# A change to a kernel

A Trainium2 kernel in raw Bass. Each change is traced through the code before it is run; then its result is given, and at the end why.

## The inputs

From the reference program:

~~~python
kernel_name = 'mk_xattn_ffn_d1_seqx_r8_2c93f0'
~~~

The reference program's inputs, by name, type and shape:

~~~text
x: float32 [16, 128, 256]
ctx_512: float32 [16, 128, 64]
L0_xattn_Wc: float32 [256, 256]
L0_xattn_bc: float32 [256]
L0_ffn_W1: float32 [1024, 256]
L0_ffn_b1: float32 [1024]
L0_ffn_W2: float32 [256, 1024]
L0_ffn_b2: float32 [256]
L0_ffn_s_act1: float32 [1]
L0_ffn_s_act2: float32 [1]
~~~

## The kernel

This version passes the check below. Parts that the changes do not touch are left out, as marked.

~~~python
import concourse.bass as bass
from concourse import mybir
from contextlib import ExitStack
def xattn_ffn(nc, x, ctx_512, Wc, bc, W1, b1, W2, b2, s_act1, s_act2, out):
    f32, bf16 = mybir.dt.float32, mybir.dt.bfloat16
    RMAX = bass.bass_isa.ReduceOp.max
    ALU, ACT, AX = mybir.AluOpType, mybir.ActivationFunctionType, mybir.AxisListType
    NB, S, D = x.shape
    DK = ctx_512.shape[2]
    F = W1.shape[0]
    H, G = 16, 4
    HD = D // H
    HG = H // G
    NH = H + G
    W = D + DK
    COMBO = 6
    KR = COMBO * HD
    KM = KR + 2
    DH = D // 128
    NF = F // 128
    AR = 2
    RING = 4
    LAST = 4
    NG = 4
    BG = NB // NG
    TG = BG * S
    EPS = 1e-5
    MAGIC = 1.5 * 2.0 ** 23
    QMAX, QMIN, UMAX = 7.0, -8.0, 15.0
    IMAX = 2.0 ** 22
    es = ExitStack()
    with es:
        def sb(name, shape, dt):
            return es.enter_context(nc.sbuf_tensor(name, shape, dt))
        def sem(name):
            return es.enter_context(nc.semaphore(name))
        X = sb("X", [S, NB, D], f32)
        QK = sb("QK", [S, NB + 1, W], f32)
        X1 = sb("X1", [S, NB, D], f32)
        Y = sb("Y", [S, NB, D], bf16)
        PARTS = sb("PARTS", [S, 2, NH, COMBO, HD], bf16)
        REST = sb("REST", [S, 2, W], f32)
        QS = sb("QS", [KM, RING, H, S], bf16)
        KS = sb("KS", [KM, RING, G, S], bf16)
        NMAX = sb("NMAX", [S, 2, H], f32)
        NMP = sb("NMP", [S, 2, 2 * H], bf16)
        NMT = sb("NMT", [2 * H, 2, S], bf16)
        V1 = sb("V1", [S, 2, G, 32], f32)
        PR = sb("PR", [S, 2, G, HG * S], f32)
        OT = sb("OT", [128, HG * S], f32)
        RSUM = sb("RSUM", [S, H], f32)
        ON = sb("ON", [S, G, HG, HD], f32)
        ONT = sb("ONT", [128, DH, S], f32)
# ... lines 54 to 58 left out
        ST2 = sb("ST2", [S, RING, 6], f32)
        MV2 = sb("MV2", [S, RING, 2], f32)
        VE2 = sb("VE2", [S, RING], f32)
        RS2 = sb("RS2", [S, RING], f32)
        RQ2 = sb("RQ2", [S, RING], f32)
        YA = sb("YA", [S, 2, D], f32)
        YB = sb("YB", [S, 2, D], f32)
        HALF = sb("HALF", [S, NB], f32)
        IDF = sb("IDF", [128, 128], f32)
        IDB = sb("IDB", [128, 128], bf16)
        MAG = sb("MAG", [128, 1], f32)
        BC = sb("BC", [S, D], f32)
        B12 = sb("B12", [128, NF + D], f32)
        SA = sb("SA", [128, 2], f32)
        SC = sb("SC", [128, 16], f32)
        WCR = sb("WCR", [128, DH, D], f32)
        WCT = sb("WCT", [128, DH, D], f32)
# ... lines 76 to 81 left out
        YT = sb("YT", [128, 2, DH, TG], bf16)
        HF = sb("HF", [128, 2, TG], f32)
        HM = sb("HM", [128, 2, TG], f32)
        HQ = sb("HQ", [128, 2, NF, TG], bf16)
        OUT = sb("OUT", [S, 2, BG, D], f32)
        TB = sb("TB", [128, NF + D], f32)
        AMAX = sb("AMAX", [128, 2], f32)
        EPST = sb("EPST", [128, 1], f32)
        WARM = sb("WARM", [128, 1], f32)
        def bank(name):
            return es.enter_context(nc.psum_tensor(name, [128, 512], f32))
        P_MAX = [bank("P_MAX0"), bank("P_MAX1")]
        P_EXP = [bank("P_EXP0"), bank("P_EXP1")]
        P_QT = bank("P_QT")
        P_KT = bank("P_KT")
        P_AT = bank("P_AT")
        P_PJ = bank("P_PJ")
        P_W = [P_PJ, P_QT, P_QT, P_KT]
        P_H = [P_MAX[0], P_MAX[1], P_KT]
        P_O = [P_AT, P_PJ]
        P_YT = P_QT
        def as_bf16(t):
            return t[:, :].bitcast(bf16)
# ... lines 105 to 112 left out
        xb_done, v1_done = sem("xb_done"), sem("v1_done")
        qt_done, qs0_done, qs1_done = sem("qt_done"), sem("qs0_done"), sem("qs1_done")
        kt_done, ks_done = sem("kt_done"), sem("ks_done")
        smax_done, max_done, nmp1_done, nmp2_done = sem("smax_done"), sem("max_done"), sem("nmp1_done"), sem("nmp2_done")
        nmt_done, nmts_done = sem("nmt_done"), sem("nmts_done")
        nm_row = [sem("nm_row0"), sem("nm_row1")]
        sexp_done, exp_done, at_done, ats_done = sem("sexp_done"), sem("exp_done"), sem("at_done"), sem("ats_done")
        back_done, rsum_done, on_done, ont_done, onts_done = (sem(n) for n in ("back_done", "rsum_done", "on_done", "ont_done", "onts_done"))
        proj_done, x1_done, st2_done, mv2_done = sem("proj_done"), sem("x1_done"), sem("st2_done"), sem("mv2_done")
        ve2_done, rs2_done, rq2_done = sem("ve2_done"), sem("rs2_done"), sem("rq2_done")
        ya_done, yb_done, y_done = sem("ya_done"), sem("yb_done"), sem("y_done")
        wct_done, wcts_done = sem("wct_done"), sem("wcts_done")
        amax_done, amaxall_done, scales = sem("amax_done"), sem("amaxall_done"), sem("scales")
        wm_done, wq_done, wt_done, wts_done = sem("wm_done"), sem("wq_done"), sem("wt_done"), sem("wts_done")
        x1b_done, warm_done = sem("x1b_done"), sem("warm_done")
        yt_done, yts_done, h_done, relu_done, hm_done, hq_done = (sem(n) for n in ("yt_done", "yts_done", "h_done", "relu_done", "hm_done", "hq_done"))
        o_done, res_done = sem("o_done"), sem("res_done")
        out_sent = [sem("out_sent0"), sem("out_sent1")]
        AHEAD = {NB + 1: ((), (), (0, 1)), NB + 2: ((2,), (), (3, 4)), NB + 3: ((5,), (6,), (7,))}
        CH = [(0, 1), (1, 4), (4, 8), (8, 12), (12, 16)]
        CC = [(0, 4), (4, 16)]
        AMX, RMX, SW, SS, RSS, CH_, RSA1, RSA2 = 0, 2, 4, 6, 8, 10, 11, 12
        QH, KH = slice(0, H), slice(H, NH)
        QSLOTS = {1: (QH, slice(0, 3)), 2: (QH, slice(3, 5)), 3: (QH, slice(5, 6))}
        KSLOTS = {1: (KH, slice(1, 6, 2)), 2: (KH, slice(0, 5, 4)), 3: (KH, slice(2, 3))}
        def static(b):
            return isinstance(b, int)
        def there(b, first=0, last=NB - 1):
            return not static(b) or first <= b <= last
        def wait(eng, s, value):
            if not static(value) or value > 0:
                eng.wait_ge(s, value)
        def pipeline(eng, step, head=None):
            head = head or (lambda it, u: None)
            for it in range(LAST):
                head(it, it)
                step(it, it)
            head(LAST, 0)
            with eng.Fori(LAST // RING, NB // RING) as k:
                for u in range(RING):
                    step(k * RING + u, u)
                    head(k * RING + u + 1, (u + 1) % RING)
            for it in range(NB, NB + LAST):
                step(it, it % RING)
                head(it + 1, (it + 1) % RING)
        def nm_rows(it, u, lag):
            return (it - u) * 16 + 32 * ((u - lag) // 2 + 1)
# ... lines 160 to 162 left out
            def load_x(c):
                a, b = CH[c]
                sp.dma_start(X[:, a:b, :], x[a:b].rearrange("b s d -> s b d")).then_inc(x_in[c], 16)
            def load_ctx(c):
                a, b = CC[c]
                sp.dma_start(QK[:, a:b, D:W], ctx_512[a:b].rearrange("b s d -> s b d")).then_inc(ctx_in[c], 16)
# ... lines 169 to 184 left out
            def step(it, u):
                b, r = it - 2, (u - 2) % RING
                if there(b):
                    sp.wait_ge(nmts_done, b + 1)
                    for part in range(2):
                        sp.dma_start(QS[KR + part:KR + part + 1, r, :, :],
                                     NMT[part * H:part * H + H, r % 2, :]).then_inc(nm_row[r % 2], 16)
# ... lines 192 to 199 left out
        def _(pool):
# ... lines 201 to 209 left out
            def rstd1(c):
                a, b = CH[c]
                pool.wait_ge(mv1_done, b)
                pool.tensor_scalar(VE1[:, a:b], MV1[:, a:b, 1], EPS, float(HD), ALU.add, ALU.mult).then_inc(ve1_done, 1)
                pool.wait_ge(ve1_done, c + 1)
                pool.tensor_tensor(RS1[:, a:b], VE1[:, a:b], HALF[:, a:b], ALU.pow).then_inc(rs1_done, 1)
            def norm1(c):
                a, b = CH[c]
                pool.tensor_scalar(NM1[:, a:b], MV1[:, a:b, 0], -1.0, 0.0, ALU.mult, ALU.add).then_inc(nm1_done, 1)
                pool.wait_ge(nm1_done, c - 1)
                pool.wait_ge(rs1_done, c + 1)
                pool.wait_ge(q_done, a)
                for i in range(a, b):
                    pool.tensor_scalar(QK[:, i, 0:D], X[:, i, :], NM1[:, i:i + 1], RS1[:, i:i + 1],
                                       ALU.add, ALU.mult).then_inc(q_done, 1)
            rstd1(0)
            pool.memset(V1[:, :, :, HD:32], 0.0).then_inc(zeroed, 1)
            pool.wait_ge(zeroed, 5)
            pool.memset(V1[:, :, :, HD:HD + 1], 1.0).then_inc(v1_done, 1)
            def rest(b, r):
                pool.wait_ge(part1_done, 2 * (b + 1))
                wait(pool, part3_done, 2 * (b - 1))
                pool.tensor_tensor(REST[:, r % 2, :].rearrange("p (h d) -> p h d", d=HD),
                                   QK[:, b, :].rearrange("p (h d) -> p h d", d=HD),
                                   PARTS[:, r % 2, :, 1, :], ALU.subtract).then_inc(rest_done, 1)
            def part3(b, r):
                pool.wait_ge(part2_done, 2 * (b + 1))
                rest_ = REST[:, r % 2, :].rearrange("p (h d) -> p h d", d=HD)
                for hs, slot in QSLOTS[3], KSLOTS[3]:
                    pool.tensor_tensor(PARTS[:, r % 2, hs, slot, :], rest_[:, hs, :].unsqueeze(2), PARTS[:, r % 2, hs, 4:5, :],
                                       ALU.subtract).then_inc(part3_done, 1)
            rest(0, 0)
            rstd1(1)
            part3(0, 0)
            pool.wait_ge(bc_in, 16)
            def step(it, u):
                if there(it + 1, 0, NB):
                    rest(it + 1, (u + 1) % RING)
                if there(it):
                    pool.wait_ge(q_done, it + 1)
                    pool.tensor_tensor(X[:, it, :], X[:, it, :], BC[:, :], ALU.add).then_inc(xb_done, 1)
                if there(it - 2):
                    b, r = it - 2, (u - 2) % RING
                    wait(pool, at_done, b - 1)
                    pool.wait_ge(ctx_in[0 if static(b) and b < CC[0][1] else 1], 16)
                    pool.tensor_copy(V1[:, r % 2, :, 0:HD],
                                     QK[:, b, D:W].rearrange("p (g d) -> p g d", g=G)).then_inc(v1_done, 1)
                if there(it + 1, 0, NB):
                    part3(it + 1, (u + 1) % RING)
                if there(it - 4):
                    b, r = it - 4, (u - 4) % RING
                    pool.wait_ge(mv2_done, b + 1)
                    pool.tensor_tensor(VE2[:, r:r + 1], MV2[:, r, 1:2], EPST[:, :], ALU.add).then_inc(ve2_done, 1)
                    pool.wait_ge(ve2_done, b + 1)
                    pool.tensor_tensor(RS2[:, r:r + 1], VE2[:, r:r + 1], HALF[:, 0:1], ALU.pow).then_inc(rs2_done, 1)
                    if static(b) and b == 0:
                        pool.wait_ge(scales, 1)
                    pool.wait_ge(rs2_done, b + 1)
                    pool.tensor_tensor(RQ2[:, r:r + 1], RS2[:, r:r + 1], SC[:, RSA1:RSA1 + 1], ALU.mult).then_inc(rq2_done, 1)
                if static(it) and it + 2 < len(CH):
                    rstd1(it + 2)
                    norm1(it + 2)
                if static(it) and it == AR - 1:
                    pool.wait_ge(amax_done, 2)
                    pool.partition_all_reduce(AMAX[:, :], SC[:, AMX:AMX + 2], 128, RMAX).then_inc(amaxall_done, 2)
            pipeline(pool, step)
            pool.wait_ge(scales, 16)
            for b in range(NB):
                pool.wait_ge(y_done, b + 1)
                pool.tensor_tensor(X1[:, b, :], X1[:, b, :], B12[:, NF:], ALU.add).then_inc(x1b_done, 1)
        @block.vector
        def _(dve):
            vec = nc.vector
            vec.memset(KS[KR:KM, :, :, :], 1.0).then_inc(ones_done, 1)
            def stats1(c):
                a, b = CH[c]
                dve.wait_ge(x_in[c], 16)
                for i in range(a, b):
                    vec.bn_stats(ST1[:, i, :], X[:, i, :]).then_inc(st1_done, 1)
                for i in range(a, b):
                    dve.wait_ge(st1_done, i + 1)
                    vec.bn_aggr(MV1[:, i, :], ST1[:, i, :]).then_inc(mv1_done, 1)
            def norm1(c):
                a, b = CH[c]
                dve.wait_ge(rs1_done, c + 1)
                for i in range(a, b):
                    vec.tensor_scalar(QK[:, i, 0:D], X[:, i, :], MV1[:, i, 0:1], RS1[:, i:i + 1],
                                      ALU.subtract, ALU.mult).then_inc(q_done, 1)
            def small(ins, n):
                ins.then_inc(scales, 1)
                dve.wait_ge(scales, n)
            stats1(0)
            norm1(0)
            stats1(1)
            norm1(1)
            def row_max(b, r, g):
                i = b * HG + g
                dve.wait_ge(smax_done, i + 1)
                if g == 0:
                    wait(dve, nmp2_done, b - 1)
                vec.tensor_reduce(NMAX[:, r % 2, g * HG:(g + 1) * HG],
                                  P_MAX[g % 2][:, :].rearrange("p (h t) -> p h t", t=S),
                                  AX.X, ALU.max, negate=True).then_inc(max_done, 1)
            def head(it, u):
                if there(it - 4):
                    b = it - 4
                    dve.wait_ge(back_done, b + 1)
                    back = P_AT[:, :].rearrange("p (h g e) -> p h g e", h=HG, g=G)
                    vec.reciprocal(RSUM[:, :].rearrange("p (h g) -> p h g", h=HG), back[:, :, :, HD]).then_inc(rsum_done, 1)
                    dve.wait_ge(rsum_done, b + 1)
                    wait(dve, ont_done, b)
                    vec.tensor_tensor(ON[:, :, :, :].rearrange("p g h d -> p h g d"), back[:, :, :, 0:HD],
                                      RSUM[:, :].rearrange("p (h g) -> p h g", h=HG).unsqueeze(3).to_broadcast([S, HG, G, HD]),
                                      ALU.mult).then_inc(on_done, 1)
                if there(it - 5) and not (static(it) and it == LAST):
                    b, r = it - 5, (u - 5) % RING
                    dve.wait_ge(rq2_done, b + 1)
                    wait(dve, yb_done, b)
                    vec.tensor_scalar(YA[:, r % 2, :], X1[:, b, :], MV2[:, r, 0:1], RQ2[:, r:r + 1],
                                      ALU.subtract, ALU.mult).then_inc(ya_done, 1)
                    dve.wait_ge(ya_done, b + 1)
                    wait(dve, y_done, b)
                    vec.tensor_scalar(YB[:, r % 2, :], YA[:, r % 2, :], QMAX, QMIN, ALU.min, ALU.max).then_inc(yb_done, 1)
                    dve.wait_ge(yb_done, b + 1)
                    vec.tensor_scalar(Y[:, b, :], YB[:, r % 2, :], MAGIC, MAGIC, ALU.add, ALU.subtract).then_inc(y_done, 1)
            def step(it, u):
                if there(it):
                    r = u % RING
                    dve.wait_ge(qt_done, 2 * it + 1)
                    wait(dve, sexp_done, G * (it - RING + 1))
                    vec.tensor_copy(QS[0:KR, r, 0:H // 2, :],
                                    as_bf16(P_QT)[0:KR, :].rearrange("p (h s) -> p h s", s=S)).then_inc(qs0_done, 1)
                if there(it - 1):
                    for g in (0, 1):
                        row_max(it - 1, (u - 1) % RING, g)
                if there(it):
                    dve.wait_ge(kt_done, it + 1)
                    wait(dve, sexp_done, G * (it - RING + 1))
                    vec.tensor_copy(KS[0:KR, r, :, :], as_bf16(P_KT)[0:KR, 0:G * S].rearrange("p (g t) -> p g t", t=S)).then_inc(ks_done, 1)
                if there(it - 1):
                    row_max(it - 1, (u - 1) % RING, 2)
                if there(it - 4):
                    b, r = it - 4, (u - 4) % RING
                    dve.wait_ge(proj_done, b + 1)
                    dve.wait_ge(xb_done, b + 1)
                    vec.tensor_tensor(X1[:, b, :], P_PJ[:, D:2 * D], X[:, b, :], ALU.add).then_inc(x1_done, 1)
                if there(it - 1):
                    b1_, r1 = it - 1, (u - 1) % RING
                    row_max(b1_, r1, 3)
                    if there(it - 4):
                        dve.wait_ge(x1_done, b + 1)
                    dve.wait_ge(max_done, HG * (b1_ + 1))
                    wait(dve, nmt_done, b1_ - 1)
                    vec.tensor_copy(NMP[:, r1 % 2, 0:H], NMAX[:, r1 % 2, :]).then_inc(nmp1_done, 1)
                if there(it - 4):
                    if not there(it - 1):
                        dve.wait_ge(x1_done, b + 1)
                    vec.bn_stats(ST2[:, r, :], X1[:, b, :]).then_inc(st2_done, 1)
                if there(it - 1):
                    if there(it - 4):
                        dve.wait_ge(st2_done, b + 1)
                    dve.wait_ge(nmp1_done, b1_ + 1)
                    vec.tensor_tensor(NMP[:, r1 % 2, H:2 * H], NMAX[:, r1 % 2, :], NMP[:, r1 % 2, 0:H],
                                      ALU.subtract).then_inc(nmp2_done, 1)
                if there(it - 4):
                    if not there(it - 1):
                        dve.wait_ge(st2_done, b + 1)
                    vec.bn_aggr(MV2[:, r, :], ST2[:, r, :]).then_inc(mv2_done, 1)
                if static(it):
                    if it == 0:
                        dve.wait_ge(sa_in, 32)
# ... lines 381 to 389 left out
                    if it == 1:
                        dve.wait_ge(wct_done, 1)
                        vec.tensor_copy(WCT[:, :, :], P_PJ[:, :].rearrange("p (j n) -> p j n", j=DH)).then_inc(wcts_done, 1)
                    if it == 3:
                        dve.wait_ge(q_done, NB)
                        vec.memset(QK[:, NB, :], 0.0).then_inc(q_done, 1)
                        w_int(0)
                        w_out(0)
                    if it == NB + 1:
                        w_out(1)
                    for f in sum(AHEAD.get(it, ()), ()):
                        quantise(0, f)
                if static(it) and it == NB:
                    scales_and_biases()
                    w_int(1)
            def w_int(w):
                dve.wait_ge(wm_done, w + 1)
                src, dst = ((W1R, W1Q), (W2R, W2Q))[w]
                vec.tensor_scalar(dst[:, :, :], src[:, :, :], MAGIC, 1.0, ALU.subtract, ALU.mult).then_inc(wq_done, 1)
            def w_out(w):
                for j in range(2):
                    i = 2 * w + j
                    dve.wait_ge(wt_done, i + 1)
                    src = as_bf16(P_W[i])[:, :]
                    if w == 0:
                        vec.tensor_copy(W1T[:, j, :], src).then_inc(wts_done, 1)
                    else:
                        vec.tensor_copy(W2T[:, j * NF // 2:(j + 1) * NF // 2, :],
                                        src.rearrange("p (f k) -> p f k", k=D)).then_inc(wts_done, 1)
            def inverse_scales():
                dve.wait_ge(amaxall_done, 2)
                small(vec.reciprocal(SC[:, RMX:RMX + 2], AMAX[:, :]), 2)
                small(vec.tensor_scalar(SC[:, RMX:RMX + 2], SC[:, RMX:RMX + 2], QMAX, 1.0, ALU.mult, ALU.mult), 3)
            def scales_and_biases():
                small(vec.tensor_scalar(SC[:, SW:SW + 2], AMAX[:, :], 1.0 / QMAX, 1.0, ALU.mult, ALU.mult), 4)
                small(vec.tensor_tensor(SC[:, SS:SS + 2], SA[:, :], SC[:, SW:SW + 2], ALU.mult), 5)
                vec.tensor_tensor(SC[:, CH_:CH_ + 1], SC[:, SS:SS + 1], SC[:, RSA2:RSA2 + 1], ALU.mult).then_inc(scales, 1)
                small(vec.reciprocal(SC[:, RSS:RSS + 2], SC[:, SS:SS + 2]), 7)
                dve.wait_ge(bias_in, 32)
                vec.tensor_scalar(B12[:, 0:NF], B12[:, 0:NF], SC[:, RSS:RSS + 1], 1.0, ALU.mult, ALU.mult).then_inc(scales, 1)
                small(vec.tensor_scalar(B12[:, NF:], B12[:, NF:], SC[:, RSS + 1:RSS + 2], 1.0, ALU.mult, ALU.mult), 9)
                small(vec.tensor_scalar(TB[:, :], B12[:, :], IMAX, -IMAX, ALU.min, ALU.max), 10)
                small(vec.tensor_tensor(B12[:, :], B12[:, :], TB[:, :], ALU.subtract), 11)
                small(vec.tensor_scalar(TB[:, :], TB[:, :], MAGIC, MAGIC, ALU.add, ALU.subtract), 12)
                small(vec.tensor_tensor(B12[:, :], B12[:, :], TB[:, :], ALU.add), 13)
                small(vec.tensor_scalar(B12[:, :], B12[:, :], 2.0 ** 31, -2.0 ** 31, ALU.min, ALU.max), 14)
                vec.tensor_scalar(B12[:, 0:NF], B12[:, 0:NF], SC[:, CH_:CH_ + 1], 1.0, ALU.mult, ALU.mult).then_inc(scales, 1)
                vec.tensor_scalar(B12[:, NF:], B12[:, NF:], SC[:, SS + 1:SS + 2], 1.0, ALU.mult, ALU.mult).then_inc(scales, 1)
            def quantise(n, f):
                i = n * NF + f
                dve.wait_ge(relu_done, i + 1)
                wait(dve, hq_done, i - 1)
                vec.tensor_scalar(HM[:, i % 2, :], HF[:, i % 2, :], UMAX, MAGIC, ALU.min, ALU.add).then_inc(hm_done, 1)
                dve.wait_ge(hm_done, i + 1)
                if f == 0:
                    wait(dve, o_done, BG * (n - 1))
                vec.tensor_scalar(HQ[:, n % 2, f, :], HM[:, i % 2, :], MAGIC, 1.0, ALU.subtract, ALU.mult).then_inc(hq_done, 1)
# ... lines 447 to 462 left out
        def _(act):
            sc = nc.scalar
            def part1(b, r):
                act.wait_ge(q_done, b + 1)
                act.wait_ge(ctx_in[0 if static(b) and b < CC[0][1] else 1], 16)
                wait(act, qt_done, 2 * (b - 1))
                wait(act, kt_done, b - 1)
                spread(QK[:, b, :], r, 1, part1_done)
            def spread(value, r, part, done):
                value = value.rearrange("p (h d) -> p h d", d=HD)
                for hs, slots in QSLOTS[part], KSLOTS[part]:
                    to = PARTS[:, r % 2, hs, slots, :]
                    sc.copy(to, value[:, hs, :].unsqueeze(2).to_broadcast(list(to.shape))).then_inc(done, 1)
            def part2(b, r):
                act.wait_ge(rest_done, b + 1)
                spread(REST[:, r % 2, :], r, 2, part2_done)
            def exps(b, r, gs):
                for g in gs:
                    act.wait_ge(sexp_done, G * b + g + 1)
                    if g == 0:
                        wait(act, at_done, b - 1)
                    sc.activation(PR[:, r % 2, g, :], P_EXP[g % 2][:, :], ACT.Exp).then_inc(exp_done, 1)
            act.wait_ge(consts_ready, 1)
            sc.activation(WARM[:, :], MAG[:, :], ACT.Exp, scale=0.0).then_inc(warm_done, 1)
            part1(0, 0)
            part2(0, 0)
            def step(it, u):
                if there(it - 4):
                    b = it - 4
                    act.wait_ge(at_done, b + 1)
                    wait(act, back_done, b)
                    sc.copy(OT[:, :], P_AT[:, :]).then_inc(ats_done, 1)
                if there(it - 3):
                    exps(it - 3, (u - 3) % RING, (0, 1))
                if there(it - 2):
                    b, r = it - 2, (u - 2) % RING
                    act.wait_ge(nmt_done, b + 1)
                    wait(act, nm_row[r % 2], nm_rows(it, u, 4))
                    sc.copy(NMT[:, r % 2, :], as_bf16(P_KT)[0:2 * H, 0:S]).then_inc(nmts_done, 1)
                if there(it + 1, 0, NB):
                    part1(it + 1, (u + 1) % RING)
                if static(it):
                    for f in AHEAD.get(it, [()] * 3)[0]:
                        relu(0, f)
                if there(it - 3):
                    exps(it - 3, (u - 3) % RING, (2, 3))
                if there(it - 4):
                    b = it - 4
                    act.wait_ge(ont_done, b + 1)
                    wait(act, proj_done, b)
                    sc.copy(ONT[:, :, :], P_PJ[:, 0:D].rearrange("p (j s) -> p j s", j=DH)).then_inc(onts_done, 1)
                if there(it + 1, 0, NB):
                    part2(it + 1, (u + 1) % RING)
                if there(it):
                    r = u % RING
                    act.wait_ge(qt_done, 2 * it + 2)
                    wait(act, sexp_done, G * (it - RING + 1))
                    sc.copy(QS[0:KR, r, H // 2:H, :],
                            as_bf16(P_QT)[0:KR, :].rearrange("p (h s) -> p h s", s=S)).then_inc(qs1_done, 1)
                if static(it) and it in (AR, NB):
                    w = int(it == NB)
                    act.wait_ge(scales, 3)
                    t = (W1R, W2R)[w]
                    sc.activation(t[:, :, :], t[:, :, :], ACT.Identity, bias=MAG[:, 0:1],
                                  scale=SC[:, RMX + w:RMX + w + 1]).then_inc(wm_done, 1)
                if static(it) and it == NB:
                    turned(0)
                if static(it):
                    for f in sum(AHEAD.get(it, [()] * 3)[1:], ()):
                        relu(0, f)
            def turned(n):
                act.wait_ge(yt_done, n + 1)
                wait(act, h_done, NF * (n - 1))
                sc.copy(YT[:, n % 2, :, :], as_bf16(P_YT)[:, :].rearrange("p (j s) -> p j s", j=DH)).then_inc(yts_done, 1)
            def relu(n, f):
                i = n * NF + f
                act.wait_ge(h_done, i + 1)
                if i == 0:
                    act.wait_ge(scales, 16)
                wait(act, hm_done, i - 1)
                sc.activation(HF[:, i % 2, :], P_H[i % 3][:, :], ACT.Relu, bias=B12[:, f:f + 1],
                              scale=SC[:, CH_:CH_ + 1]).then_inc(relu_done, 1)
            pipeline(act, step)
            for n in range(NG):
# ... lines 547 to 552 left out
        def _(pe):
            mm, tr = nc.tensor.matmul, nc.tensor.transpose
            def q_turn(b, r, half):
                for j in range(H // 2):
                    last = tr(as_bf16(P_QT)[0:KR, j * S:(j + 1) * S],
                              PARTS[:, r % 2, half * (H // 2) + j, :, :].rearrange("p c d -> p (c d)"), IDB[:, :])
                last.then_inc(qt_done, 1)
            def k_turn(b, r):
                for g in range(G):
                    last = tr(as_bf16(P_KT)[0:KR, g * S:(g + 1) * S],
                              PARTS[:, r % 2, H + g, :, :].rearrange("p c d -> p (c d)"), IDB[:, :])
                last.then_inc(kt_done, 1)
            def scores_max(b, r, g):
                i = HG * b + g
                wait(pe, max_done, i - 1)
                for hh in range(HG):
                    last = mm(P_MAX[g % 2][:, hh * S:(hh + 1) * S], QS[0:KR, r, g * HG + hh, :], KS[0:KR, r, g, :],
                              start=True, stop=True)
                last.then_inc(smax_done, 1)
            def scores_exp(b, r, g):
                i = HG * b + g
                wait(pe, exp_done, i - 1)
                mm(P_EXP[g % 2][:, :], KS[:, r, g, :], QS[:, r, g * HG:(g + 1) * HG, :],
                   start=True, stop=True).then_inc(sexp_done, 1)
            pe.wait_ge(consts_ready, 3)
            def step(it, u):
                b1_, b2_, b3_, b4_ = (it - l for l in (1, 2, 3, 4))
                r1, r2, r3, r4 = ((u - l) % RING for l in (1, 2, 3, 4))
                if there(b3_):
                    if static(b3_) and b3_ == 0:
                        pe.wait_ge(ones_done, 1)
                    pe.wait_ge(nm_row[r3 % 2], nm_rows(it, u, 3))
                    for g in (0, 1):
                        scores_exp(b3_, r3, g)
                if there(b4_):
                    pe.wait_ge(ats_done, b4_ + 1)
                    for hh in range(HG):
                        last = tr(P_AT[:, hh * S:(hh + 1) * S], OT[:, hh * S:(hh + 1) * S], IDF[:, :])
                    last.then_inc(back_done, 1)
                if static(it):
                    for f in AHEAD.get(it, [()] * 3)[0]:
                        hidden(0, f)
                if there(b1_):
                    pe.wait_ge(ks_done, b1_ + 1)
                    pe.wait_ge(qs0_done, b1_ + 1)
                    for g in (0, 1):
                        scores_max(b1_, r1, g)
                if there(b2_):
                    pe.wait_ge(nmp2_done, b2_ + 1)
                    wait(pe, nmts_done, b2_)
                    tr(as_bf16(P_KT)[0:2 * H, 0:S], NMP[:, r2 % 2, :], IDB[:, :]).then_inc(nmt_done, 1)
                if there(it):
                    pe.wait_ge(part3_done, 2 * (it + 1))
                    wait(pe, qs1_done, it)
                    q_turn(it, u, 0)
                if there(b3_):
                    for g in (2, 3):
                        scores_exp(b3_, r3, g)
                if there(b4_):
                    pe.wait_ge(on_done, b4_ + 1)
                    wait(pe, x1_done, b4_)
                    if static(b4_) and b4_ == 0:
                        pe.wait_ge(wcts_done, 1)
                    on = ON[:, :, :, :].rearrange("p g h d -> p (g h d)")
                    for j in range(DH):
                        last = tr(P_PJ[:, j * S:(j + 1) * S], on[:, j * 128:(j + 1) * 128], IDF[:, :])
                    last.then_inc(ont_done, 1)
                if static(it):
                    for f in AHEAD.get(it, [()] * 3)[1]:
                        hidden(0, f)
                if there(it):
                    wait(pe, nmts_done, it - 1)
                    k_turn(it, u)
                    pe.wait_ge(qs0_done, it + 1)
                    q_turn(it, u, 1)
                if there(b1_):
                    pe.wait_ge(qs1_done, b1_ + 1)
                    for g in (2, 3):
                        scores_max(b1_, r1, g)
                if there(b3_):
                    pe.wait_ge(exp_done, G * (b3_ + 1))
                    pe.wait_ge(v1_done, b3_ + 2)
                    wait(pe, on_done, b3_)
                    for g in range(G):
                        last = mm(P_AT[32 * g:32 * (g + 1), :], V1[:, r3 % 2, g, :], PR[:, r3 % 2, g, :],
                                  start=True, stop=True, tile_position=(0, 32 * g))
                    last.then_inc(at_done, 1)
                if there(b4_):
                    pe.wait_ge(onts_done, b4_ + 1)
                    for j in range(DH):
                        last = mm(P_PJ[:, D:2 * D], ONT[:, j, :], WCT[:, j, :], start=(j == 0), stop=(j == DH - 1))
                    last.then_inc(proj_done, 1)
                if static(it) and it == 1:
                    pe.wait_ge(wc_in, 16)
                    for j in range(DH):
                        for m in range(DH):
                            last = tr(P_PJ[:, j * D + m * 128:j * D + (m + 1) * 128],
                                      WCR[:, m, j * 128:(j + 1) * 128], IDF[:, :])
                    last.then_inc(wct_done, 1)
                if static(it) and it == NB:
                    turn(0)
                if static(it) and it in (3, NB + 1):
                    weights(int(it != 3))
                if static(it) and it == 3:
                    pe.wait_ge(wts_done, 2)
                if static(it):
                    for f in AHEAD.get(it, [()] * 3)[2]:
                        hidden(0, f)
            def weights(w):
                pe.wait_ge(wq_done, w + 1)
                for j in range(2):
                    if w == 0:
                        pe.wait_ge(wcts_done, 1)
                        pe.wait_ge(qs1_done, 4)
                    else:
                        pe.wait_ge((yts_done, nmts_done)[j], (1, NB)[j])
                    for m in range(NF):
                        if w == 0:
                            src = W1Q[:, m, j * 128:(j + 1) * 128]
                        else:
                            f, dh = j * NF // 2 + m // DH, m % DH
                            src = W2Q[:, dh, f * 128:(f + 1) * 128]
                        last = tr(as_bf16(P_W[2 * w + j])[:, m * 128:(m + 1) * 128], src, IDB[:, :])
                    last.then_inc(wt_done, 1)
            def turn(n):
                pe.wait_ge(y_done, BG * (n + 1))
                wait(pe, yts_done, n)
                if n == 0:
                    pe.wait_ge(qs1_done, NB)
                if n == 1:
                    pe.wait_ge(wts_done, 4)
                for j in range(DH):
                    for s in range(BG):
                        last = tr(as_bf16(P_YT)[:, (j * BG + s) * S:(j * BG + s + 1) * S],
                                  Y[:, n * BG + s, j * 128:(j + 1) * 128], IDB[:, :])
                last.then_inc(yt_done, 1)
            def hidden(n, f):
                i = n * NF + f
                wait(pe, relu_done, i - 2)
                if i == 0:
                    pe.wait_ge(yts_done, 1)
                    pe.wait_ge(wts_done, 2)
                    pe.wait_ge(max_done, HG * NB)
                if i == 2:
                    pe.wait_ge(wts_done, 4)
                for j in range(DH):
                    last = mm(P_H[i % 3][:, :], W1T[:, j, f * 128:(f + 1) * 128], YT[:, n % 2, j, :],
                              start=(j == 0), stop=(j == DH - 1))
                last.then_inc(h_done, 1)
            def output(n, s):
                b = n * BG + s
                wait(pe, res_done, b - 1)
                for f in range(NF):
                    if s == 0:
                        pe.wait_ge(hq_done, n * NF + f + 1)
                    last = mm(P_O[s % 2][:, 0:D], HQ[:, n % 2, f, s * S:(s + 1) * S], W2T[:, f, :],
                              start=(f == 0), stop=(f == NF - 1))
                last.then_inc(o_done, 1)
            pipeline(pe, step)
            pe.wait_ge(x1_done, NB)
            for n in range(NG + 1):
                if n < NG:
# ... lines 715 to 723 left out
_INS = ['x', 'ctx_512', 'L0_xattn_Wc', 'L0_xattn_bc', 'L0_ffn_W1', 'L0_ffn_b1', 'L0_ffn_W2', 'L0_ffn_b2',
        'L0_ffn_s_act1', 'L0_ffn_s_act2']
def kernel(**inputs):
# ... lines 727 to 732 left out
    for name in _INS:
        a = _np.ascontiguousarray(inputs[name])
        arrays[f"in_{name}"] = a
        args.append(nc.dram_tensor(f"in_{name}", a.shape, _mybir.dt.from_np(a.dtype), kind="ExternalInput").ap())
    out = nc.dram_tensor("out_x", inputs['x'].shape, _mybir.dt.float32, kind="ExternalOutput").ap()
# ... lines 738 to 741 left out
~~~

## The check

Each version is built for the chip and then run in the instruction-level simulator with its race detector on. The run must end, and the outputs must be finite and agree with the reference within bounds. A version can fail by a data race, a semaphore race, a deadlock, NaN or inf, wrong values, a read of memory that it has not written, or a refusal by the build. The simulator fills memory that was never written with NaN and refuses most reads of bytes that still belong to an earlier tile. The race detector takes semaphore waits and drains, with what follows from them, as order. Queue order serves between TensorE's matmuls and transposes, except in the row-tile case below; on another engine it does not order a compute instruction's write after an earlier compute instruction's read, whatever the distance. It also counts as data races, when nothing orders them, two engines on one PSUM bank and 32-partition quadrant, reads included; two matmuls from different row tiles of one tiling mode into one bank and quadrant; and two Pool instructions in which different Q7 cores both read or both write the same 16 partitions, the cores being counted from each operand's start partition. A wait on an engine's compute instruction covers its earlier compute instructions. Most reads of SBUF or PSUM bytes last written under another tensor's name are refused, padding included.

## Change 1, to the kernel above

~~~diff
--- before.py
+++ after.py
@@ -128,7 +128,7 @@
         yt_done, yts_done, h_done, relu_done, hm_done, hq_done = (sem(n) for n in ("yt_done", "yts_done", "h_done", "relu_done", "hm_done", "hq_done"))
         o_done, res_done = sem("o_done"), sem("res_done")
         out_sent = [sem("out_sent0"), sem("out_sent1")]
-        AHEAD = {NB + 1: ((), (), (0, 1)), NB + 2: ((2,), (), (3, 4)), NB + 3: ((5,), (6,), (7,))}
+        AHEAD = {NB + 2: ((), (), (0, 1)), NB + 3: ((2, 3), (4, 5), (6, 7))}
         CH = [(0, 1), (1, 4), (4, 8), (8, 12), (12, 16)]
         CC = [(0, 4), (4, 16)]
         AMX, RMX, SW, SS, RSS, CH_, RSA1, RSA2 = 0, 2, 4, 6, 8, 10, 11, 12
@@ -242,6 +242,17 @@
             rstd1(1)
             part3(0, 0)
             pool.wait_ge(bc_in, 16)
+            def head(it, u):
+                if there(it - 5) and not (static(it) and it == LAST):
+                    b, r = it - 5, (u - 5) % RING
+                    pool.wait_ge(mv2_done, b + 1)
+                    pool.tensor_tensor(VE2[:, r:r + 1], MV2[:, r, 1:2], EPST[:, :], ALU.add).then_inc(ve2_done, 1)
+                    pool.wait_ge(ve2_done, b + 1)
+                    pool.tensor_tensor(RS2[:, r:r + 1], VE2[:, r:r + 1], HALF[:, 0:1], ALU.pow).then_inc(rs2_done, 1)
+                    if static(b) and b == 0:
+                        pool.wait_ge(scales, 1)
+                    pool.wait_ge(rs2_done, b + 1)
+                    pool.tensor_tensor(RQ2[:, r:r + 1], RS2[:, r:r + 1], SC[:, RSA1:RSA1 + 1], ALU.mult).then_inc(rq2_done, 1)
             def step(it, u):
                 if there(it + 1, 0, NB):
                     rest(it + 1, (u + 1) % RING)
@@ -256,23 +267,13 @@
                                      QK[:, b, D:W].rearrange("p (g d) -> p g d", g=G)).then_inc(v1_done, 1)
                 if there(it + 1, 0, NB):
                     part3(it + 1, (u + 1) % RING)
-                if there(it - 4):
-                    b, r = it - 4, (u - 4) % RING
-                    pool.wait_ge(mv2_done, b + 1)
-                    pool.tensor_tensor(VE2[:, r:r + 1], MV2[:, r, 1:2], EPST[:, :], ALU.add).then_inc(ve2_done, 1)
-                    pool.wait_ge(ve2_done, b + 1)
-                    pool.tensor_tensor(RS2[:, r:r + 1], VE2[:, r:r + 1], HALF[:, 0:1], ALU.pow).then_inc(rs2_done, 1)
-                    if static(b) and b == 0:
-                        pool.wait_ge(scales, 1)
-                    pool.wait_ge(rs2_done, b + 1)
-                    pool.tensor_tensor(RQ2[:, r:r + 1], RS2[:, r:r + 1], SC[:, RSA1:RSA1 + 1], ALU.mult).then_inc(rq2_done, 1)
                 if static(it) and it + 2 < len(CH):
                     rstd1(it + 2)
                     norm1(it + 2)
                 if static(it) and it == AR - 1:
                     pool.wait_ge(amax_done, 2)
                     pool.partition_all_reduce(AMAX[:, :], SC[:, AMX:AMX + 2], 128, RMAX).then_inc(amaxall_done, 2)
-            pipeline(pool, step)
+            pipeline(pool, step, head)
             pool.wait_ge(scales, 16)
             for b in range(NB):
                 pool.wait_ge(y_done, b + 1)
@@ -311,6 +312,13 @@
                                   P_MAX[g % 2][:, :].rearrange("p (h t) -> p h t", t=S),
                                   AX.X, ALU.max, negate=True).then_inc(max_done, 1)
             def head(it, u):
+                late = there(it - 5) and not (static(it) and it == LAST)
+                b5, r5 = it - 5, (u - 5) % RING
+                if late:
+                    dve.wait_ge(proj_done, b5 + 1)
+                    dve.wait_ge(xb_done, b5 + 1)
+                    vec.tensor_tensor(X1[:, b5, :], P_PJ[:, D:2 * D], X[:, b5, :], ALU.add).then_inc(x1_done, 1)
+                    dve.wait_ge(x1_done, b5 + 1)
                 if there(it - 4):
                     b = it - 4
                     dve.wait_ge(back_done, b + 1)
@@ -321,60 +329,47 @@
                     vec.tensor_tensor(ON[:, :, :, :].rearrange("p g h d -> p h g d"), back[:, :, :, 0:HD],
                                       RSUM[:, :].rearrange("p (h g) -> p h g", h=HG).unsqueeze(3).to_broadcast([S, HG, G, HD]),
                                       ALU.mult).then_inc(on_done, 1)
-                if there(it - 5) and not (static(it) and it == LAST):
-                    b, r = it - 5, (u - 5) % RING
-                    dve.wait_ge(rq2_done, b + 1)
-                    wait(dve, yb_done, b)
-                    vec.tensor_scalar(YA[:, r % 2, :], X1[:, b, :], MV2[:, r, 0:1], RQ2[:, r:r + 1],
+                if late:
+                    vec.bn_stats(ST2[:, r5, :], X1[:, b5, :]).then_inc(st2_done, 1)
+                    dve.wait_ge(st2_done, b5 + 1)
+                if there(it - 1):
+                    row_max(it - 1, (u - 1) % RING, 0)
+                if late:
+                    vec.bn_aggr(MV2[:, r5, :], ST2[:, r5, :]).then_inc(mv2_done, 1)
+                if there(it - 1):
+                    row_max(it - 1, (u - 1) % RING, 1)
+                if late:
+                    dve.wait_ge(rq2_done, b5 + 1)
+                    wait(dve, yb_done, b5)
+                    vec.tensor_scalar(YA[:, r5 % 2, :], X1[:, b5, :], MV2[:, r5, 0:1], RQ2[:, r5:r5 + 1],
                                       ALU.subtract, ALU.mult).then_inc(ya_done, 1)
-                    dve.wait_ge(ya_done, b + 1)
-                    wait(dve, y_done, b)
-                    vec.tensor_scalar(YB[:, r % 2, :], YA[:, r % 2, :], QMAX, QMIN, ALU.min, ALU.max).then_inc(yb_done, 1)
-                    dve.wait_ge(yb_done, b + 1)
-                    vec.tensor_scalar(Y[:, b, :], YB[:, r % 2, :], MAGIC, MAGIC, ALU.add, ALU.subtract).then_inc(y_done, 1)
+                    dve.wait_ge(ya_done, b5 + 1)
+                    wait(dve, y_done, b5)
+                    vec.tensor_scalar(YB[:, r5 % 2, :], YA[:, r5 % 2, :], QMAX, QMIN, ALU.min, ALU.max).then_inc(yb_done, 1)
+                    dve.wait_ge(yb_done, b5 + 1)
+                    vec.tensor_scalar(Y[:, b5, :], YB[:, r5 % 2, :], MAGIC, MAGIC, ALU.add, ALU.subtract).then_inc(y_done, 1)
             def step(it, u):
-                if there(it):
-                    r = u % RING
-                    dve.wait_ge(qt_done, 2 * it + 1)
-                    wait(dve, sexp_done, G * (it - RING + 1))
-                    vec.tensor_copy(QS[0:KR, r, 0:H // 2, :],
-                                    as_bf16(P_QT)[0:KR, :].rearrange("p (h s) -> p h s", s=S)).then_inc(qs0_done, 1)
-                if there(it - 1):
-                    for g in (0, 1):
-                        row_max(it - 1, (u - 1) % RING, g)
+                r = u % RING
+                b1_, r1 = it - 1, (u - 1) % RING
                 if there(it):
                     dve.wait_ge(kt_done, it + 1)
                     wait(dve, sexp_done, G * (it - RING + 1))
                     vec.tensor_copy(KS[0:KR, r, :, :], as_bf16(P_KT)[0:KR, 0:G * S].rearrange("p (g t) -> p g t", t=S)).then_inc(ks_done, 1)
-                if there(it - 1):
-                    row_max(it - 1, (u - 1) % RING, 2)
-                if there(it - 4):
-                    b, r = it - 4, (u - 4) % RING
-                    dve.wait_ge(proj_done, b + 1)
-                    dve.wait_ge(xb_done, b + 1)
-                    vec.tensor_tensor(X1[:, b, :], P_PJ[:, D:2 * D], X[:, b, :], ALU.add).then_inc(x1_done, 1)
-                if there(it - 1):
-                    b1_, r1 = it - 1, (u - 1) % RING
+                if there(b1_):
+                    row_max(b1_, r1, 2)
                     row_max(b1_, r1, 3)
-                    if there(it - 4):
-                        dve.wait_ge(x1_done, b + 1)
                     dve.wait_ge(max_done, HG * (b1_ + 1))
                     wait(dve, nmt_done, b1_ - 1)
                     vec.tensor_copy(NMP[:, r1 % 2, 0:H], NMAX[:, r1 % 2, :]).then_inc(nmp1_done, 1)
-                if there(it - 4):
-                    if not there(it - 1):
-                        dve.wait_ge(x1_done, b + 1)
-                    vec.bn_stats(ST2[:, r, :], X1[:, b, :]).then_inc(st2_done, 1)
-                if there(it - 1):
-                    if there(it - 4):
-                        dve.wait_ge(st2_done, b + 1)
+                if there(it):
+                    dve.wait_ge(qt_done, 2 * it + 2)
+                    wait(dve, sexp_done, G * (it - RING + 1))
+                    vec.tensor_copy(QS[0:KR, r, H // 2:H, :],
+                                    as_bf16(P_QT)[0:KR, :].rearrange("p (h s) -> p h s", s=S)).then_inc(qs1_done, 1)
+                if there(b1_):
                     dve.wait_ge(nmp1_done, b1_ + 1)
                     vec.tensor_tensor(NMP[:, r1 % 2, H:2 * H], NMAX[:, r1 % 2, :], NMP[:, r1 % 2, 0:H],
                                       ALU.subtract).then_inc(nmp2_done, 1)
-                if there(it - 4):
-                    if not there(it - 1):
-                        dve.wait_ge(st2_done, b + 1)
-                    vec.bn_aggr(MV2[:, r, :], ST2[:, r, :]).then_inc(mv2_done, 1)
                 if static(it):
                     if it == 0:
                         dve.wait_ge(sa_in, 32)
@@ -396,12 +391,12 @@
                         w_int(0)
                         w_out(0)
                     if it == NB + 1:
+                        scales_and_biases()
+                        w_int(1)
+                    if it == NB + 2:
                         w_out(1)
                     for f in sum(AHEAD.get(it, ()), ()):
                         quantise(0, f)
-                if static(it) and it == NB:
-                    scales_and_biases()
-                    w_int(1)
             def w_int(w):
                 dve.wait_ge(wm_done, w + 1)
                 src, dst = ((W1R, W1Q), (W2R, W2Q))[w]
@@ -494,18 +489,23 @@
                     sc.copy(OT[:, :], P_AT[:, :]).then_inc(ats_done, 1)
                 if there(it - 3):
                     exps(it - 3, (u - 3) % RING, (0, 1))
+                if there(it + 1, 0, NB):
+                    part1(it + 1, (u + 1) % RING)
+                ahead(it, 0)
+                if there(it - 3):
+                    exps(it - 3, (u - 3) % RING, (2, 3))
                 if there(it - 2):
                     b, r = it - 2, (u - 2) % RING
                     act.wait_ge(nmt_done, b + 1)
                     wait(act, nm_row[r % 2], nm_rows(it, u, 4))
                     sc.copy(NMT[:, r % 2, :], as_bf16(P_KT)[0:2 * H, 0:S]).then_inc(nmts_done, 1)
-                if there(it + 1, 0, NB):
-                    part1(it + 1, (u + 1) % RING)
-                if static(it):
-                    for f in AHEAD.get(it, [()] * 3)[0]:
-                        relu(0, f)
-                if there(it - 3):
-                    exps(it - 3, (u - 3) % RING, (2, 3))
+                if there(it):
+                    r = u % RING
+                    act.wait_ge(qt_done, 2 * it + 1)
+                    wait(act, sexp_done, G * (it - RING + 1))
+                    sc.copy(QS[0:KR, r, 0:H // 2, :],
+                            as_bf16(P_QT)[0:KR, :].rearrange("p (h s) -> p h s", s=S)).then_inc(qs0_done, 1)
+                ahead(it, 1)
                 if there(it - 4):
                     b = it - 4
                     act.wait_ge(ont_done, b + 1)
@@ -513,12 +513,6 @@
                     sc.copy(ONT[:, :, :], P_PJ[:, 0:D].rearrange("p (j s) -> p j s", j=DH)).then_inc(onts_done, 1)
                 if there(it + 1, 0, NB):
                     part2(it + 1, (u + 1) % RING)
-                if there(it):
-                    r = u % RING
-                    act.wait_ge(qt_done, 2 * it + 2)
-                    wait(act, sexp_done, G * (it - RING + 1))
-                    sc.copy(QS[0:KR, r, H // 2:H, :],
-                            as_bf16(P_QT)[0:KR, :].rearrange("p (h s) -> p h s", s=S)).then_inc(qs1_done, 1)
                 if static(it) and it in (AR, NB):
                     w = int(it == NB)
                     act.wait_ge(scales, 3)
@@ -527,8 +521,10 @@
                                   scale=SC[:, RMX + w:RMX + w + 1]).then_inc(wm_done, 1)
                 if static(it) and it == NB:
                     turned(0)
-                if static(it):
-                    for f in sum(AHEAD.get(it, [()] * 3)[1:], ()):
+                ahead(it, 2)
+            def ahead(it, place):
+                if static(it) and it in AHEAD:
+                    for f in AHEAD[it][place]:
                         relu(0, f)
             def turned(n):
                 act.wait_ge(yt_done, n + 1)
@@ -575,39 +571,44 @@
                 mm(P_EXP[g % 2][:, :], KS[:, r, g, :], QS[:, r, g * HG:(g + 1) * HG, :],
                    start=True, stop=True).then_inc(sexp_done, 1)
             pe.wait_ge(consts_ready, 3)
-            def step(it, u):
-                b1_, b2_, b3_, b4_ = (it - l for l in (1, 2, 3, 4))
-                r1, r2, r3, r4 = ((u - l) % RING for l in (1, 2, 3, 4))
+            def head(it, u):
+                b3_, r3, b5_ = it - 3, (u - 3) % RING, it - 5
                 if there(b3_):
                     if static(b3_) and b3_ == 0:
                         pe.wait_ge(ones_done, 1)
                     pe.wait_ge(nm_row[r3 % 2], nm_rows(it, u, 3))
                     for g in (0, 1):
                         scores_exp(b3_, r3, g)
+                if there(b5_) and not (static(it) and it == LAST):
+                    pe.wait_ge(onts_done, b5_ + 1)
+                    for j in range(DH):
+                        last = mm(P_PJ[:, D:2 * D], ONT[:, j, :], WCT[:, j, :], start=(j == 0), stop=(j == DH - 1))
+                    last.then_inc(proj_done, 1)
+            def step(it, u):
+                b1_, b2_, b3_, b4_ = (it - l for l in (1, 2, 3, 4))
+                r1, r2, r3, r4 = ((u - l) % RING for l in (1, 2, 3, 4))
                 if there(b4_):
                     pe.wait_ge(ats_done, b4_ + 1)
                     for hh in range(HG):
                         last = tr(P_AT[:, hh * S:(hh + 1) * S], OT[:, hh * S:(hh + 1) * S], IDF[:, :])
                     last.then_inc(back_done, 1)
-                if static(it):
-                    for f in AHEAD.get(it, [()] * 3)[0]:
-                        hidden(0, f)
+                if there(b2_):
+                    pe.wait_ge(nmp2_done, b2_ + 1)
+                    wait(pe, ks_done, b1_ + 1)
+                    tr(as_bf16(P_KT)[0:2 * H, 0:S], NMP[:, r2 % 2, :], IDB[:, :]).then_inc(nmt_done, 1)
+                ahead(it, 0)
+                if there(b3_):
+                    for g in (2, 3):
+                        scores_exp(b3_, r3, g)
                 if there(b1_):
                     pe.wait_ge(ks_done, b1_ + 1)
                     pe.wait_ge(qs0_done, b1_ + 1)
                     for g in (0, 1):
                         scores_max(b1_, r1, g)
-                if there(b2_):
-                    pe.wait_ge(nmp2_done, b2_ + 1)
-                    wait(pe, nmts_done, b2_)
-                    tr(as_bf16(P_KT)[0:2 * H, 0:S], NMP[:, r2 % 2, :], IDB[:, :]).then_inc(nmt_done, 1)
                 if there(it):
                     pe.wait_ge(part3_done, 2 * (it + 1))
                     wait(pe, qs1_done, it)
                     q_turn(it, u, 0)
-                if there(b3_):
-                    for g in (2, 3):
-                        scores_exp(b3_, r3, g)
                 if there(b4_):
                     pe.wait_ge(on_done, b4_ + 1)
                     wait(pe, x1_done, b4_)
@@ -617,14 +618,10 @@
                     for j in range(DH):
                         last = tr(P_PJ[:, j * S:(j + 1) * S], on[:, j * 128:(j + 1) * 128], IDF[:, :])
                     last.then_inc(ont_done, 1)
-                if static(it):
-                    for f in AHEAD.get(it, [()] * 3)[1]:
-                        hidden(0, f)
+                ahead(it, 1)
                 if there(it):
                     wait(pe, nmts_done, it - 1)
                     k_turn(it, u)
-                    pe.wait_ge(qs0_done, it + 1)
-                    q_turn(it, u, 1)
                 if there(b1_):
                     pe.wait_ge(qs1_done, b1_ + 1)
                     for g in (2, 3):
@@ -637,11 +634,9 @@
                         last = mm(P_AT[32 * g:32 * (g + 1), :], V1[:, r3 % 2, g, :], PR[:, r3 % 2, g, :],
                                   start=True, stop=True, tile_position=(0, 32 * g))
                     last.then_inc(at_done, 1)
-                if there(b4_):
-                    pe.wait_ge(onts_done, b4_ + 1)
-                    for j in range(DH):
-                        last = mm(P_PJ[:, D:2 * D], ONT[:, j, :], WCT[:, j, :], start=(j == 0), stop=(j == DH - 1))
-                    last.then_inc(proj_done, 1)
+                if there(it):
+                    pe.wait_ge(qs0_done, it + 1)
+                    q_turn(it, u, 1)
                 if static(it) and it == 1:
                     pe.wait_ge(wc_in, 16)
                     for j in range(DH):
@@ -651,12 +646,14 @@
                     last.then_inc(wct_done, 1)
                 if static(it) and it == NB:
                     turn(0)
-                if static(it) and it in (3, NB + 1):
+                if static(it) and it in (3, NB + 2):
                     weights(int(it != 3))
                 if static(it) and it == 3:
                     pe.wait_ge(wts_done, 2)
-                if static(it):
-                    for f in AHEAD.get(it, [()] * 3)[2]:
+                ahead(it, 2)
+            def ahead(it, place):
+                if static(it) and it in AHEAD:
+                    for f in AHEAD[it][place]:
                         hidden(0, f)
             def weights(w):
                 pe.wait_ge(wq_done, w + 1)
@@ -708,7 +705,7 @@
                     last = mm(P_O[s % 2][:, 0:D], HQ[:, n % 2, f, s * S:(s + 1) * S], W2T[:, f, :],
                               start=(f == 0), stop=(f == NF - 1))
                 last.then_inc(o_done, 1)
-            pipeline(pe, step)
+            pipeline(pe, step, head)
             pe.wait_ge(x1_done, NB)
             for n in range(NG + 1):
                 if n < NG:
~~~

### Trace

1. The hunks in order.
 - `AHEAD`: hidden tiles 0,1 go to it=NB+2, and 2..7 to NB+3 in three places.
 - Pool: the VE2/RS2/RQ2 block moves from `step` (b=it-4) to `head` (b=it-5).
 - DVE `head`: gains the X1 add from P_PJ, ST2, MV2 and row_max 0,1.
 - DVE `step`: the copy of QS half 0 is gone, and a copy of half 1 with `qs1_done` is added after KS and row_max 2,3.
 - DVE: `scales_and_biases`/`w_int(1)` go to NB+1, and `w_out(1)` to NB+2.
 - ACT: the NMT copy comes after exps 2,3. The half 0 copy (`qs0_done`) follows, and the half 1 copy is removed. `ahead` is added.
 - PE: `head` takes scores_exp 0,1 and the projection (b5). The NMP transpose into P_KT moves ahead with a new wait `wait(pe, ks_done, b1_ + 1)`. `q_turn(it,u,1)` goes after the P_AT matmuls, and `weights(1)` goes to NB+2.

2. Sizes. `P_MAX` of 512 columns holds HG*S, so S=128. `P_PJ[:, D:2 * D]` fills a bank with D=256. HD=16 and KR=96. `CH` ends at 16, so NB=16. `pipeline` gives head/step 0..3, head(4), then loop trips with step 4..15 and head 5..16, then step 16..19 and head 17..20.

3. Are the head indices right? At head(4), it-5=-1 is excluded. In the loop, head(5) has b5=0 and head(16) has b5=11, b3=13, b1=15, all valid. Head(20) has b5=15. Row semaphore: head(4), u=0, lag 3 gives 64+32*(-2+1)=32, which is the first pair of DMAs on `nm_row1` for b=1. Counts of x1, proj, mv2 and rq2 each reach 16. Nothing wrong here.

4. P_QT: can half 1 overwrite half 0 before ACT reads it? `pe.wait_ge(qs0_done, it + 1)` stands before `q_turn(it, u, 1)`, and ACT raises it after its copy. The next half 0 has `wait(pe, qs1_done, it)`, raised by DVE. `turn(0)` waits `qs1_done` 16. Closed.

5. P_PJ: the projection of b5 in head(it) waits `onts_done, b5_ + 1`. DVE reads after `proj_done`. The ON transposes of step(it) have `wait(pe, x1_done, b4_)`, equal to b5+1, met in DVE head(it). So PE, ACT and DVE take turns on the bank. At step 3, `weights(0)` uses P_PJ and P_QT, and `wts_done, 2` precedes head(4). Closed.

6. A middle trip, it=8, for a cycle.
 - DVE head(8) needs `proj_done` 4 (PE head 8) and `back_done` 5 (start of PE step 8, after ACT's OT copy). Row_max(7,0) needs PE's scores_max g=0, which needs `qs0_done` 8 from ACT step 7. The g=2 matmuls need `max_done` 29, given in DVE head(8) before its `rq2_done` wait.
 - `rq2_done` 4 comes from Pool head(8), after `mv2_done` 4, raised earlier in the same DVE head.
 - `k_turn(8)` needs `nmts_done` 7, from ACT step 8. ACT reaches that after exps 2,3, whose scores PE issues earlier in step 8.
 - `q_turn(8,1)` needs `qs0_done` 9, also ACT step 8.
 - DVE step 8 then takes KS, row_max 2,3 and QS half 1. No cycle.

7. Reuse of DVE buffers. NMAX[r%2] for b has `wait(dve, nmp2_done, b - 1)`, which covers the reader b-2. MV2 slot r5 was last read by Pool at b-4 and by YA at b-4. DVE has since waited `rq2_done` and `ya_done` for that b. QS and KS overwrites keep the wait on `sexp_done` of G*(it-3), and scores_exp(it-4) all groups come after its scores_max on TensorE. In the Trainium skill's PSUM page, matmuls complete in program order, so this holds.

8. P_KT: the transpose of NMP writes 32 partitions of the bank that k_turn(it-1) filled and DVE reads in the KS copy. The new wait supplies that order: at it=2, b2=0 and b1=1, `ks_done` must be 2, raised in DVE steps 0 and 1. At it=8 it must be 8, from DVE step 7. At it=16, b1=15, it must be 16, from DVE step 15. The order is right for these trips.

9. The last trip of that block. Its guard is `if there(b2_):`, so it also runs at it=17, where b2=15. There b1_=16, and `wait(pe, ks_done, b1_ + 1)` asks for 17. Does `wait` skip it? It skips only static values of 0 or less, so the instruction is emitted. How many increments exist? DVE's `ks_done` sits under `if there(it):`, which holds for it=0..15: four static, twelve in the loop, none at 16 or later. That is 16 in total. The memset of KS raises `ones_done`, not this semaphore. Some DVE, sync and final lines are left out. An extra increment there would have to come from code outside the printed KS copy, and none is seen. The old code waited `nmts_done, b2_` here, which was 15 and reachable.

10. Consequence. PE stops at step(17) before the transpose for b=15. `nmt_done` stays at 15. ACT step 17 waits at `nmt_done, b + 1` = 16 for ever. `nmts_done` stays at 15 and sync waits for 16. DVE step 17 runs `scales_and_biases`, then head(18) waits `back_done` 15, which PE step 18 would raise. Pool cannot finish either, since it needs `mv2_done` and `y_done` from DVE. No engine can release PE.

11. The tail otherwise. `weights(1)` at 18 has `yts_done` 1 and `nmts_done` 16 for P_QT and P_KT. Hidden 0,1 wait `max_done` 64, and hidden 2 waits `wts_done` 4 for P_KT. ACT relu(4) waits `hm_done` 3 from quantise(2) in DVE step 19, whose head(19) does not depend on relu(4). The tail would be consistent if reached.

12. `scales`: Pool's guard `static(b) and b == 0` never fires for the symbolic first trip. RSA1 is ordered through `mv2_done`, since DVE's early scale work precedes it with its own waits. No earlier race comes from this.

13. Weighing. The printed counts give one fault, certain on every schedule: PE at it=17 waits for `ks_done` 17 while 16 increments exist. The bank and slot checks before that point close. The forecast is a hang near the pipeline's drain, with the left-out lines the only reserve.

Verdict before the run: it deadlocks (chance of passing: 3 in 100).

### Result

The version deadlocked.

~~~text
DeadlockException: Deadlock detected!
simulate(): machine quiescent with 22 timeline(s) still parked — deadlock:
  core 0 I-104: parked on SemWait { wait: SyncWait { sync_type: semaphore, id: 138, ant_name: Some("nmts_done"), wait_mode: sem_ge_imm, wait_value: Some(16), wait_reg: None }, receive_overhead_ns: 0 }
  core 0 I-1584: parked on SemWait { wait: SyncWait { sync_type: semaphore, id: 141, ant_name: Some("sexp_done"), wait_mode: sem_ge_imm, wait_value: Some(59), wait_reg: None }, receive_overhead_ns: 8 }
  core 0 I-2402: parked on SemWait { wait: SyncWait { sync_type: semaphore, id: 132, ant_name: Some("ks_done"), wait_mode: sem_ge_imm, wait_value: Some(17), wait_reg: None }, receive_overhead_ns: 29 }
  core 0 I-416: parked on SemWait { wait: SyncWait { sync_type: semaphore, id: 153, ant_name: Some("mv2_done"), wait_mode: sem_ge_imm, wait_value: Some(14), wait_reg: None }, receive_overhead_ns: 35 }
[cut]
~~~

## Trying a fix

Step 9 found it: the PE line `wait(pe, ks_done, b1_ + 1)` asks for 17 at it=17, matching I-2402. `nmts_done` 16 and `mv2_done` 14 follow; `sexp_done` 59 shows ACT parked in `exps` for b=14, before step 10's `nmt_done`. The wait needs b1_'s own guard.

~~~diff
--- before.py
+++ after.py
@@ -595,5 +595,6 @@
                 if there(b2_):
                     pe.wait_ge(nmp2_done, b2_ + 1)
-                    wait(pe, ks_done, b1_ + 1)
+                    if there(b1_):
+                        pe.wait_ge(ks_done, b1_ + 1)
                     tr(as_bf16(P_KT)[0:2 * H, 0:S], NMP[:, r2 % 2, :], IDB[:, :]).then_inc(nmt_done, 1)
                 ahead(it, 0)
~~~

At it=17 no wait is emitted, and PE already holds `ks_done` 16 from it=16, so DVE's last read of P_KT is covered. ACT's read for b=14 is covered by head(17), whose `nm_row` wait of 256 follows `nmts_done` 15. All earlier trips keep the wait. The drain through hidden 0 to 7 closes on printed counts. The left-out tail, and races that the hang may have hidden, remain the risk. Chance of passing: 87 in 100.

The patched version passed the check.

The run confirms the patch and the drain to its end, in the simulator only; the patched version was not run on a chip. It cures the fault: the wait stays for it=2..16, and at it=17 there is no KS copy left to wait for. It gives up no overlap and no part of the change. "The wait needs b1_'s own guard" is too strong: capping the awaited value at 16 would serve as well.

## Why change 1 failed

The deciding rule comes from the code's counts: a wait for at least a count can end only if the increments made add up to that count, and `wait` drops only static values of 0 or less.

Before the change, the transpose of NMP stood after the `if there(b1_):` block, whose `pe.wait_ge(ks_done, b1_ + 1)` kept it behind the KS copy out of P_KT and asked for nothing at it=17.

A chip would hang too (not run): the Trainium skill's page on debugging hangs lists unsatisfiable semaphore waits as a cause.

The trace in hindsight. The forecast before the first run was right, and step 9 decided it.

Step 10 is false in two places. "ACT step 17 waits at `nmt_done, b + 1` = 16" is wrong, as the try says: ACT stops earlier, in `exps`. "head(18) waits `back_done` 15" is not the first stop: the new X1 block stands before it and waits for `proj_done` 14, since TensorE reached 13 in head(17).

Step 9 set aside the left-out lines, and the message bears it out: no unseen increment reaches 17. Step 12 rested on left-out scale lines. The patched version settles steps 11 and 12 for the simulator only.

To carry over. When a wait for another pipeline stage is added under a different stage's guard, evaluate its value on the drain trips, where the guard still holds but the awaited stage has ended, and compare it with the total number of increments.
